# A change to a kernel

A Trainium2 kernel in raw Bass. Each change is traced through the code before it is run; then its result is given, and at the end why.

## The inputs

From the reference program:

~~~python
kernel_name = 'mk_lm_tower_d2_tok_ids1024_r4_e3ac26'
~~~

The reference program's inputs, by name, type and shape:

~~~text
x: int32 [2, 1024]
L0_tok_emb_table: float32 [64, 179]
L0_tok_proj_w: float32 [77, 2112]
L0_tok_proj_b: float32 [77]
L0_tok_window: float32 [64]
L0_attn_gamma: float32 [256]
L0_attn_beta: float32 [256]
L0_attn_f_in_w: float32 [1024, 256]
L0_attn_f_conv_w: float32 [512, 1, 4]
L0_attn_f_conv_b: float32 [512]
L0_attn_f_xproj_w: float32 [48, 512]
L0_attn_f_dt_w: float32 [512, 16]
L0_attn_f_dt_b: float32 [512]
L0_attn_f_A_log: float32 [512, 16]
L0_attn_f_D: float32 [512]
L0_attn_f_out_w: float32 [256, 512]
L0_attn_b_in_w: float32 [1024, 256]
L0_attn_b_conv_w: float32 [512, 1, 4]
L0_attn_b_conv_b: float32 [512]
L0_attn_b_xproj_w: float32 [48, 512]
L0_attn_b_dt_w: float32 [512, 16]
L0_attn_b_dt_b: float32 [512]
L0_attn_b_A_log: float32 [512, 16]
L0_attn_b_D: float32 [512]
L0_attn_b_out_w: float32 [256, 512]
L0_ffn_W: float32 [256, 256]
L0_ffn_b: float32 [256]
L0_ffn_lora_down: float32 [4, 100]
L0_ffn_lora_up: float32 [50, 4]
L0_ffn_down_aux: float32 [100, 256]
L0_ffn_up_aux: float32 [256, 50]
L1_attn_wq: float32 [256, 256]
L1_attn_wk: float32 [256, 256]
L1_attn_wv: float32 [256, 256]
L1_ffn_w1: float32 [1024, 256]
L1_ffn_b1: float32 [1024]
L1_ffn_w2: float32 [256, 1024]
L1_ffn_b2: float32 [256]
~~~

## The kernel

This version passes the check below. Parts that the changes do not touch are left out, as marked.

~~~python
from contextlib import ExitStack
import concourse.bass as bass
from concourse import mybir
ALU = mybir.AluOpType
ACT = mybir.ActivationFunctionType
F32 = mybir.dt.float32
I32 = mybir.dt.int32
F16 = mybir.dt.float16
FP8 = mybir.dt.float8e4
AX_X = mybir.AxisListType.X
P = 128
BATCH, SEQ = 2, 1024
TOK = BATCH * SEQ
TILES = TOK // P
DM = 256
KD = DM // P
VOCAB = 64
NFFT = 64
FREQ = NFFT // 2 + 1
FRAMES = 1 + SEQ // NFFT
NFR = BATCH * FRAMES
EMB = int(DM * 0.7)
ENC = DM - EMB
DI = 2 * DM
MI = DI // P
NST = 16
RANK = 16
CHUNK = 512
CHUNKS_PER_SEQ = SEQ // CHUNK
STEP = 128
STEPS = CHUNK // STEP
# ... lines 32 to 35 left out
ONE = 1
RING = UNR
AHEAD = 2
BANK = 512
FR_BANK = BANK // (2 * FREQ)
FR_BANKS = -(-NFR // FR_BANK)
LOW = RANK + 2 * NST
BIAS_ROW, ZERO_ROW = 64, 96
HID = 4 * DM
MH = HID // P
UDIM, DDIM, LRANK = 50, 100, 4
QT = SEQ // P
SCALE = 1.0 / DM ** 0.5
PLAN = ([("lin", g) for g in range(4)] + [("qkv", 0), ("qkv", 1), ("attn", 0), ("qkv", 2), ("qkv", 3),
        ("attn", 1)] + [("mlp", g) for g in range(4)])
ROUNDS = [s for s in PLAN if s[0] != "attn"]
CHUNKS = [(b, d, h) for b in range(BATCH) for d, h in ((0, 0), (0, 1), (1, 1), (1, 0))]
NCH = len(CHUNKS)
def opens_pass(c):
# ... lines 55 to 61 stand in the diff
        def sb(name, shape, dt=F32, where=ctx):
            return where.enter_context(nc.sbuf_tensor(name, shape, dt))
        def sem(name):
# ... lines 65 to 73 left out
        psum = ctx.enter_context(nc.psum_tensor("psum", [P, 8, BANK], F32))
        bank = [psum[:, i, :] for i in range(8)]
        mamba = ExitStack()
        normT = sb("normT", [P, KD, TOK], where=mamba)
        in_w = sb("in_w", [P, 2, KD, 2 * DI], where=mamba)
# ... lines 79 to 85 left out
        affine = sb("affine", [P, 2, KD], where=mamba)
# ... lines 87 to 99 left out
        u_s = sb("u_s", [P, 2, MI, CHUNK], where=mamba)
        z_s = sb("z_s", [P, 2, MI, CHUNK], where=mamba)
        dt_s = sb("dt_s", [P, 2, MI, CHUNK], where=mamba)
        dtu_s = sb("dtu_s", [P, 2, MI, CHUNK], where=mamba)
        u_pre = sb("u_pre", [P, MI, CHUNK + 4], where=mamba)
# ... lines 105 to 115 left out
        state = sb("state", [P, UNR, MI, CHUNK], where=mamba)
        b_bc = sb("b_bc", [P, 2, CHUNK], where=mamba)
        c_bc = sb("c_bc", [P, 2, CHUNK], where=mamba)
        carry = sb("carry", [P, NST, MI], where=mamba)
        gated = sb("gated", [P, MI, CHUNK], where=mamba)
# ... lines 121 to 152 stand in the diff
        v = sb("v", [P, BATCH, SEQ // P, DM], where=tail)
        probs = sb("probs", [P, 2, SEQ], where=tail)
        probsT = sb("probsT", [P, 2, SEQ // P, P], where=tail)
        peak = sb("peak", [P, 2], where=tail)
        neg_peak = sb("neg_peak", [P, 2], where=tail)
        total = sb("total", [P, 2], where=tail)
        inv_total = sb("inv_total", [P, 2], where=tail)
        hid_q = sb("hid_q", [P, 2, MH, CHUNK], FP8, where=tail)
        mlp_q = sb("mlp_q", [P, 2, 2 * DM], F16, where=tail)
# ... lines 162 to 188 left out
        z_projected = sem("z_projected")
# ... lines 190 to 200 left out
        dt_ready = sem("dt_ready")
# ... lines 202 to 210 left out
        y_ready = sem("y_ready")
        y_gated = sem("y_gated")
        out_projected = sem("out_projected")
        resid_added = sem("resid_added")
        stored = sem("stored")
        tail_early = sem("tail_early")
        tail_late = sem("tail_late")
        lora_done = sem("lora_done")
        lora_copied = sem("lora_copied")
        lin_w_ready = sem("lin_w_ready")
        quantised = sem("quantised")
# ... lines 222 to 243 left out
        hid_done = sem("hid_done")
        hid_ready = sem("hid_ready")
        mlp_done = sem("mlp_done")
# ... lines 247 to 253 stand in the diff
        zero_row = row_w[ZERO_ROW:ZERO_ROW + 1, 0, :].bitcast(mybir.dt.bfloat16)
        U_BANK, Z_BANK = bank[4], bank[5]
        decay = bank[6:8]
        def chunk_start(c):
            b, _, h = CHUNKS[c]
            return b * SEQ + h * CHUNK
        def step_at(c, j):
            return j * STEP if CHUNKS[c][1] == 0 else j * -STEP + (STEPS - 1) * STEP
        def at(off, n):
            return bass.ds(off, n)
        def build_diag(eng, c):
            d = CHUNKS[c][1]
            if c > 0:
                eng.wait_ge(conv_done, STEPS * c)
# ... lines 268 to 276 left out
        def xt_users(eng, r):
            kind, g = ROUNDS[r]
# ... lines 279 to 284 left out
        def attns_before(r):
            at_ = PLAN.index(ROUNDS[r])
# ... lines 287 to 289 left out
        def _(sp):
            for dst, src in ((frame_ids[:, :], g("frame_ids")), (vocab_row[:, :], g("vocab_row")),
                             (dft[:, :], g("dft")), (window[:, :], g("window"))):
                sp.dma_start(dst, src).then_inc(frames_loaded, 16)
            for dst, src in ((proj_w[:, :, :], g("proj_w")), (enc[NFR:NFR + 1, :], g("proj_b")),
                             (ids[:, :], g("ids").to_broadcast([VOCAB, TOK])),
                             (vocab_col[:, :], g("vocab_col")),
                             (table[:, :], g("table")), (interp[:, :], g("interp"))):
                sp.dma_start(dst, src).then_inc(front_loaded, 16)
            sp.dma_start(ident[:, :], g("ident")).then_inc(mamba_loaded, 16)
            sp.dma_start(affine[:, 0, :], g("gamma")).then_inc(mamba_loaded, 16)
            sp.dma_start(affine[:, 1, :], g("beta")).then_inc(mamba_loaded, 16)
            for d, n in enumerate("fb"):
                sp.dma_start(in_w[:, d, :, :], g(n + "_in_w").rearrange("(k p) n -> p k n", p=P)).then_inc(mamba_loaded, 16)
                sp.dma_start(conv_w[:, d, :, :], g(n + "_conv_w").rearrange("(m p) k -> p m k", p=P)).then_inc(mamba_loaded, 16)
                sp.dma_start(row_w[BIAS_ROW:BIAS_ROW + 1, d, :], g(n + "_conv_b")).then_inc(mamba_loaded, 16)
                sp.dma_start(xp_w[:, d, :, :], g(n + "_xproj_w").rearrange("(m p) n -> p m n", p=P)).then_inc(mamba_loaded, 16)
                sp.dma_start(row_w[0:LOW + 1, d, :], g(n + "_dt_w")).then_inc(mamba_loaded, 16)
                sp.dma_start(a_neg[:, d, :, :], g(n + "_A_log").rearrange("p (n m) -> p n m", m=MI)).then_inc(mamba_loaded, 16)
                sp.dma_start(d_skip[:, d, :], g(n + "_D")).then_inc(mamba_loaded, 16)
                sp.dma_start(out_w[:, d, :, :], g(n + "_out_w").rearrange("(m p) n -> p m n", p=P)).then_inc(mamba_loaded, 16)
            def load_state(c, j, q):
                n = UNR * j + q
                for i, (dst, loaded, used) in enumerate(((b_bc, b_loaded, drive_ready),
                                                         (c_bc, c_loaded, weighted_ready))):
                    sp.wait_ge(used, NST * c + n - 2 + 1 + AHEAD)
                    sp.dma_start(dst[:, q % 2, :],
                                 bc_dram[slot_of(c), at(n + NST * i, 1), :].to_broadcast([P, CHUNK])
                                 ).then_inc(loaded[q % 2], 16)
            for c in range(NCH):
                sp.wait_ge(bc_stored, 16 * STEPS * (c + 1) + ONE)
                with sp.Fori(0, STEPS) as j:
                    load_state(c, j, 0)
                    load_state(c, j, 1)
                    load_state(c, j, 2)
                    load_state(c, j, 3)
            sp.wait_ge(z_projected, STEPS * NCH)
            for dst, src in ((up_aux[:, :], g("up_aux")), (down_aux[:, :], g("down_aux")),
                             (lora_down[:, :], g("lora_down")), (lora_up[:, :], g("lora_up")),
                             (lin_w[:, :, :], g("lin_w").rearrange("(k p) n -> p k n", p=P)),
# ... lines 330 to 343 stand in the diff
                sp.dma_start(o[:, 2 * h:2 * h + 2, :], resid[:, 2 * h:2 * h + 2, :]).then_inc(stored, 16)
            sp.wait_ge(stored, 16 * (TILES // 2))
        @block.gpsimd
        def _(pool):
            for i, credit in enumerate((scanned, weighted_ready, drive_ready)):
                pool.memset(credits[:, i:i + 1], 0.0).then_inc(credit, AHEAD)
            pool.memset(credits[:, 3:4], 0.0).then_inc(reduced, RING)
            for i, credit in enumerate((transposed, norm_copied, low_copied, z_gated, u_gated, dt_ready,
                                        dt_projected, bc_stored)):
                pool.memset(credits[:, 4 + i:5 + i], 0.0).then_inc(credit, ONE)
# ... lines 354 to 362 left out
            def make_dtu(c, j):
                s, off = slot_of(c), step_at(c, j)
                pool.wait_ge(dt_ready, STEPS * c + j + 1 + ONE)
                pool.wait_ge(u_gated, STEPS * c + j + 1 + ONE)
                pool.tensor_tensor(dtu_s[:, s, :, at(off, STEP)], dt_s[:, s, :, at(off, STEP)],
                                   u_s[:, s, :, at(off, STEP)], ALU.mult).then_inc(dtu_ready, 1)
            def drive(c, j, q):
# ... lines 370 to 372 left out
                pool.tensor_tensor(state[:, q, :, :], dtu_s[:, slot_of(c), :, :],
                                   b_bc[:, q % 2, :].unsqueeze(1).to_broadcast([P, MI, CHUNK]),
                                   ALU.mult).then_inc(drive_ready, 1)
            def body(c, j, first):
                drive(c, j, 0)
                drive(c, j, 1)
                if c + 1 < NCH and not first:
# ... lines 380 to 382 left out
            with pool.Fori(0, STEPS) as j:
                make_dtu(0, j)
            pool.wait_ge(transposed, GROUPS + ONE)
            for c in range(NCH):
                pool.wait_ge(dtu_ready, STEPS * (c + 1))
                body(c, 0, first=True)
                with pool.Fori(1, STEPS) as j:
# ... lines 390 to 399 stand in the diff
                    for t in range(4 * g_, 4 * g_ + 4):
# ... lines 401 to 406 stand in the diff
                    for w, dst in enumerate((qT, kT)):
                        pool.wait_ge(rope_mul, 8 * g_ + 4 * (w + 1))
                        pool.tensor_tensor(dst[:, b, 0, at_:at_ + CHUNK], rope[:, w, 0, :], rope[:, w, 1, :],
                                           ALU.add).then_inc(rope_add, 1)
                        pool.tensor_tensor(dst[:, b, 1, at_:at_ + CHUNK], rope[:, w, 2, :], rope[:, w, 3, :],
                                           ALU.subtract).then_inc(rope_add, 1)
        @block.tensor
        def _(pe):
            pe.wait_ge(frame_ready, 2)
            for f in range(NFR):
                k, r = divmod(f, FR_BANK)
                mm = pe.matmul(bank[k][0:VOCAB, 2 * FREQ * r:2 * FREQ * (r + 1)], frame_hot[:, f, :],
                               dft_win[:, :], start=True, stop=True)
                if r == FR_BANK - 1 or f == NFR - 1:
                    mm.then_inc(spectrum_ready, 1)
            pe.wait_ge(mag_ready, 1)
            pe.wait_ge(front_loaded, 16 * FRONT_LOADS)
            for f in range(FREQ):
                mm = pe.matmul(bank[5][0:NFR, 0:ENC], mag[:, :, f], proj_w[:, f, :],
                               start=(f == 0), stop=(f == FREQ - 1))
            mm.then_inc(enc_ready, 1)
            pe.wait_ge(enc_copied, 1)
            pe.wait_ge(mamba_loaded, 16 * MAMBA_LOADS)
            def embed(i):
                pe.wait_ge(hot_ready, i + 1)
                pe.wait_ge(interp_ready, i + 1)
                for p in range(GRP):
                    pe.matmul(bank[p][:, 0:EMB], group_hot[:, p, :], table[:, :], start=True, stop=True)
                    mm = pe.matmul(bank[p][:, EMB:DM], interp_group[:, p, :], enc[:, :], start=True, stop=True)
                mm.then_inc(embedded, 1)
            def transpose_group(i):
                pe.wait_ge(norm_copied, i + ONE)
                for p in range(GRP):
                    pe.wait_ge(norm_ready, GRP * i + p + 1)
                    for k in range(KD):
                        mm = pe.transpose(bank[6 + p // 2][:, (p % 2) * DM + k * P:(p % 2) * DM + (k + 1) * P],
                                          norm2[:, p, k * P:(k + 1) * P], ident[:, :])
                mm.then_inc(transposed, 1)
# ... lines 445 to 448 left out
            def project(c, j, dst, first):
                d = CHUNKS[c][1]
                tok = chunk_start(c) + step_at(c, j)
                for m in range(MI):
                    for k in range(KD):
                        mm = pe.matmul(dst[:, m * STEP:(m + 1) * STEP],
                                       in_w[:, d, k, first + m * P:first + (m + 1) * P],
                                       normT[:, k, at(tok, STEP)], start=(k == 0), stop=(k == KD - 1))
                return mm
            def project_u(c, j):
                pe.wait_ge(low_copied, STEPS * c + j + ONE)
                project(c, j, U_BANK, 0).then_inc(u_projected, 1)
            def project_z(c, j):
                pe.wait_ge(dt_ready, STEPS * c + j + ONE)
                project(c, j, Z_BANK, DI).then_inc(z_projected, 1)
            def convolve(c, j):
                s, d = STEPS * c + j, CHUNKS[c][1]
                pe.wait_ge(u_copied, s + 1)
                off = step_at(c, j)
                for m in range(MI):
# ... lines 469 to 471 left out
                    for k in range(4):
                        shift = k if d == 0 else 3 - k
                        mm = pe.matmul(U_BANK[:, m * STEP:(m + 1) * STEP], diag[:, m, k, :],
                                       u_pre[:, m, at(off + shift, STEP)], start=False, stop=(k == 3))
                mm.then_inc(conv_done, 1)
            def x_project(c, j):
                s, d = STEPS * c + j, CHUNKS[c][1]
                pe.wait_ge(u_gated, s + 1 + ONE)
                for m in range(MI):
                    mm = pe.matmul(U_BANK[0:LOW, 0:STEP], xp_w[:, d, m, :],
                                   u_s[:, slot_of(c), m, at(step_at(c, j), STEP)],
                                   start=(m == 0), stop=(m == MI - 1))
                mm.then_inc(x_projected, 1)
            def dt_project(c, j):
                s, d = STEPS * c + j, CHUNKS[c][1]
                pe.wait_ge(low_copied, s + 1 + ONE)
                pe.wait_ge(z_gated, s + 1 + ONE)
                for m in range(MI):
                    mm = pe.matmul(Z_BANK[:, m * STEP:(m + 1) * STEP], row_w[0:LOW + 1, d, m * P:(m + 1) * P],
                                   low[0:LOW + 1, :], start=True, stop=True)
                mm.then_inc(dt_projected, 1)
            def reduce_state(c, j, q):
                pe.wait_ge(weighted_ready, NST * c + UNR * j + q + 1 + AHEAD)
                for m in range(MI):
# ... lines 496 to 505 stand in the diff
                            mm = pe.matmul(dst[:, r * DM:(r + 1) * DM], gated[:, m, t * P:(t + 1) * P],
                                           out_w[:, d, m, :], start=(m == 0), stop=(m == MI - 1))
                    mm.then_inc(out_projected, 1)
# ... lines 509 to 511 left out
            pe.wait_ge(norm_copied, 1 + ONE)
            project_u(0, 0)
            def start_step(j, groups):
# ... lines 515 to 518 left out
                if groups > 0:
                    project_u(0, j + 1)
                if groups > 1:
                    pe.wait_ge(embed_used, j + 2)
                    embed(j + 2)
                if groups > 0:
                    transpose_group(j + 1)
            with pe.Fori(0, GROUPS - 2) as j:
                start_step(j, groups=2)
            start_step(GROUPS - 2, groups=1)
            start_step(GROUPS - 1, groups=0)
            pe.wait_ge(norm_copied, GROUPS + ONE)
            def open_sums(c):
                pe.wait_ge(resid_added, 2 * c)
                for m in range(MI):
                    pe.matmul(bank[m][:, :], zero_row[:, 0:P], zero_row[:, 0:BANK], start=True, stop=False,
                              skip_group_check=True)
            def ahead(c, j, last):
                return (c + 2, 0) if last else (c + 1, j + 1)
            def body(c, j, first=False, last=False):
                nc_, nj = ahead(c, j, last)
# ... lines 540 to 546 stand in the diff
                reduce_state(c, j, 0)
                if more:
                    dt_project(c + 1, j)
                if nc_ < NCH:
                    project_u(nc_, nj)
                reduce_state(c, j, 1)
                if last:
                    reduce_state(c, j, 2)
                    reduce_state(c, j, 3)
                    if nc_ < NCH:
                        pe.wait_ge(diag_ready, nc_ // CHUNKS_PER_SEQ + 1)
                        pe.wait_ge(edge_ready, nc_ + 1)
                if nc_ < NCH:
                    convolve(nc_, nj)
                if not last:
                    reduce_state(c, j, 2)
                if nc_ < NCH:
# ... lines 564 to 591 stand in the diff
                    pe.wait_ge(xt_copied, 2 * r)
                pe.wait_ge(probs_ready, attns_before(r))
                for k in range(KD):
                    for t in range(4):
                        mm = pe.transpose(bank[k][:, t * P:(t + 1) * P], norm4[:, t, k * P:(k + 1) * P], ident[:, :])
                    mm.then_inc(xt_transposed, 1)
            def token_major(dsts, x_, w_, n, done, halves=range(2)):
                for h in halves:
                    for t in range(2):
                        for k in range(n):
                            mm = pe.matmul(dsts[h][:, t * DM:(t + 1) * DM],
                                           x_[:, k, (2 * h + t) * P:(2 * h + t + 1) * P], w_[:, k, :],
                                           start=(k == 0), stop=(k == n - 1))
                    mm.then_inc(done, 1)
            def attend_scores(a):
# ... lines 607 to 610 left out
                for c0 in range(0, keys, BANK):
                    n = min(BANK, keys - c0)
                    for k in range(KD):
                        mm = pe.matmul(bank[2 * (a % 2) + c0 // BANK][:, 0:n], qT[:, b, k, i * P:(i + 1) * P],
                                       kT[:, b, k, c0:c0 + n], start=(k == 0), stop=(k == KD - 1))
                mm.then_inc(scores_done, 1)
            def attend_values(a):
# ... lines 618 to 620 left out
                for h in range(-(-n // 4)):
# ... lines 622 to 624 left out
                    for t in range(4 * h, min(4 * h + 4, n)):
                        mm = pe.transpose(bank[4 + past % 2][:, (t % 4) * P:(t % 4 + 1) * P],
                                          probs[:, a % 2, t * P:(t + 1) * P], ident[:, :])
                    mm.then_inc(probs_transposed, 1)
# ... lines 629 to 631 left out
                    pe.wait_ge(attn_added, a - 1)
                pe.wait_ge(probs_copied, copies_before(a + 1))
                for t in range(n):
# ... lines 635 to 641 stand in the diff
                    if r < len(ROUNDS) and attns_before(r) == attns_before(r - 1):
                        transpose_norm(r)
                if kind != "attn":
                    pe.wait_ge(xt_copied, 2 * (r + 1))
                    x_ = xT[:, r % 2, :, :]
                    r += 1
                if kind == "lin":
# ... lines 649 to 651 left out
                    token_major(bank[2:4], x_, lin_w, KD, lin_done, [0])
                    transpose_next()
                    token_major(bank[2:4], x_, lin_w, KD, lin_done, [1])
# ... lines 655 to 660 stand in the diff
                        pe.wait_ge(rope_mul, 8 * g_)
                        pe.wait_ge(v_copied, 2 * g_)
                    for w, weight in enumerate((wq, wk)):
                        for m in range(KD):
                            for k in range(KD):
                                mm = pe.matmul(bank[4 + 2 * w + m], weight[:, k, m * P:(m + 1) * P], x_[:, k, :],
                                               start=(k == 0), stop=(k == KD - 1))
                            mm.then_inc(qk_done, 1)
                    transpose_next()
                    token_major(bank[2:4], x_, wv, KD, v_done)
# ... lines 671 to 680 left out
                if kind == "mlp":
                    if g_ == 0:
                        pe.wait_ge(attn_added, 2 * QT)
                        pe.wait_ge(quantised, 2)
                    for m in range(MH):
# ... lines 686 to 690 left out
                        for k in range(KD):
                            mm = pe.matmul(bank[2 + n % 4], w1[:, k, m * P:(m + 1) * P], x_[:, k, :],
                                           start=(k == 0), stop=(k == KD - 1))
                        mm.then_inc(hid_done, 1)
# ... lines 695 to 697 left out
                    token_major(bank[6:8], hid_q[:, g_ % 2, :, :], w2_q, MH, mlp_done)
        @block.scalar
        def _(act):
            for k in range(FR_BANKS):
                n = min(FR_BANK, NFR - k * FR_BANK)
                act.wait_ge(spectrum_ready, k + 1)
                act.activation(squares[:, k * FR_BANK:k * FR_BANK + n, :],
                               bank[k][0:VOCAB, 0:n * 2 * FREQ].rearrange("p (f c) -> p f c", c=2 * FREQ),
# ... lines 706 to 709 left out
            def cut_interp(i):
                act.copy(interp_group[:, :, :], interp[:, at(i * GRP * P, GRP * P)].rearrange("p (t n) -> p t n", t=GRP)
# ... lines 712 to 716 left out
            def deviation(round_):
                act.wait_ge(norm_step, NORM_STEPS * round_ + 2 * GRP)
                act.activation(std[:, :], meanvar[:, :, 1], ACT.Sqrt, bias=eps[:, 0:1]).then_inc(std_ready, 1)
            def copy_group(i):
                act.wait_ge(transposed, i + 1 + ONE)
                for k in range(KD):
                    ins = act.activation(normT[:, k, at(i * GRP * P, GRP * P)].rearrange("p (b t n) -> p b t n", b=2, t=2),
                                         psum[:, 6:8, :].rearrange("p b (t k n) -> p k b t n", t=2, k=KD)[:, k],
# ... lines 725 to 728 left out
            deviation(0)
            deviation(1)
            copy_group(0)
            def open_edge(c):
                d = CHUNKS[c][1]
                if c > 0:
                    act.wait_ge(conv_done, STEPS * c)
                    act.wait_ge(u_copied, STEPS * c)
                new = u_pre[:, :, 0:3] if d == 0 else u_pre[:, :, CHUNK:CHUNK + 3]
                old = u_pre[:, :, CHUNK:CHUNK + 3] if d == 0 else u_pre[:, :, 0:3]
                act.copy(new, zeros[:, :, :] if opens_pass(c) else old).then_inc(edge_ready, 1)
            def copy_u(c, j):
                s, d = STEPS * c + j, CHUNKS[c][1]
                act.wait_ge(u_projected, s + 1)
                act.copy(u_pre[:, :, at(step_at(c, j) + (3 if d == 0 else 0), STEP)],
                         U_BANK[:, :].rearrange("p (m t) -> p m t", m=MI)).then_inc(u_copied, 1)
            def tanh_z(c, j):
                act.wait_ge(z_projected, STEPS * c + j + 1)
                act.activation(z_s[:, slot_of(c), :, at(step_at(c, j), STEP)],
                               Z_BANK[:, :].rearrange("p (m t) -> p m t", m=MI), ACT.Tanh).then_inc(z_tanh, 1)
            def tanh_u(c, j):
                act.wait_ge(conv_done, STEPS * c + j + 1)
                act.activation(u_s[:, slot_of(c), :, at(step_at(c, j), STEP)],
                               U_BANK[:, :].rearrange("p (m t) -> p m t", m=MI), ACT.Tanh).then_inc(u_tanh, 1)
            def store_step(c, j):
                act.wait_ge(low_copied, STEPS * c + j + 1 + ONE)
                act.dma_start(bc_dram[slot_of(c), :, at(step_at(c, j), STEP)],
                             low[RANK:LOW, :]).then_inc(bc_stored, 16)
            def exp_dt(c, j):
                s = STEPS * c + j
                dst = dt_s[:, slot_of(c), :, at(step_at(c, j), STEP)]
                act.wait_ge(dt_projected, s + 1 + ONE)
                act.activation(dst, Z_BANK[:, :].rearrange("p (m t) -> p m t", m=MI), ACT.Abs).then_inc(dt_soft, 1)
                act.wait_ge(dt_soft, 3 * s + 1)
                act.sem_inc(wait_carrier, 1)
                act.activation(dst, dst, ACT.Exp, scale=-1.0).then_inc(dt_soft, 1)
            def log_dt(c, j):
                s = STEPS * c + j
                dst = dt_s[:, slot_of(c), :, at(step_at(c, j), STEP)]
                act.wait_ge(dt_soft, 3 * s + 2)
                act.sem_inc(wait_carrier, 1)
                act.activation(dst, dst, ACT.Ln, bias=1.0).then_inc(dt_soft, 1)
# ... lines 771 to 774 left out
                    act.wait_ge(scanned, MI * (NST * c + n) + m - 1 + AHEAD)
                    act.activation(decay[m % 2], dt_s[:, slot_of(c), m, :], ACT.Exp,
                                   scale=a_neg[:, d, at(n, 1), m]).then_inc(decay_ready, 1)
# ... lines 778 to 797 stand in the diff
                start_step(j, groups=2)
            start_step(GROUPS - 2, groups=1)
            start_step(GROUPS - 1, groups=0)
            def body(c, j, first=False, last=False):
                more = c + 1 < NCH
                decays(c, j, 0)
                if more:
                    if first:
                        act.wait_ge(y_gated, MI * c)
                    tanh_u(c + 1, j)
                    tanh_z(c + 1, j)
# ... lines 809 to 813 left out
                if last:
                    if c + 2 < NCH:
                        open_edge(c + 2)
                        copy_u(c + 2, 0)
                elif more:
                    copy_u(c + 1, j + 1)
                decays(c, j, 3)
                if more:
                    log_dt(c + 1, j)
            open_edge(1)
            copy_u(1, 0)
            for c in range(NCH):
                act.wait_ge(dt_ready, STEPS * (c + 1) + ONE)
# ... lines 827 to 839 stand in the diff
            def copy_norm(r):
                if r >= 2:
                    xt_users(act, r - 2)
                for k in range(KD):
                    act.wait_ge(xt_transposed, 2 * r + k + 1)
                    act.copy(xT[:, r % 2, k, :], bank[k]).then_inc(xt_copied, 1)
# ... lines 846 to 855 left out
            def copy_probs(a):
# ... lines 857 to 859 left out
                for h in range(-(-n // 4)):
# ... lines 861 to 863 left out
                    act.copy(probsT[:, a % 2, 4 * h:4 * h + m, :],
                             bank[4 + past % 2][:, 0:m * P].rearrange("p (t q) -> p t q", t=m)).then_inc(probs_copied, 1)
# ... lines 866 to 868 left out
            for kind, g_ in PLAN:
                if kind != "attn":
                    r += 1
                    if r < len(ROUNDS):
# ... lines 873 to 875 left out
                if kind == "qkv":
                    b = g_ // 2
                    for h in range(2):
                        act.wait_ge(v_done, 2 * g_ + h + 1)
                        t0 = 4 * (g_ % 2) + 2 * h
                        act.copy(v[:, b, t0:t0 + 2, :],
                                 bank[2 + h].rearrange("p (t d) -> p t d", t=2)).then_inc(v_copied, 1)
                if kind == "attn":
                    exp_scores(QT * g_)
                    exp_scores(QT * g_ + 1)
                    for a in range(QT * g_, QT * (g_ + 1)):
                        copy_probs(a)
                        if a + 2 < QT * (g_ + 1):
# ... lines 889 to 894 stand in the diff
                            copy_norm(r)
                        act.wait_ge(hid_done, n + 1)
                        if m == 0 and g_ >= 2:
                            act.wait_ge(mlp_done, 2 * (g_ - 1))
                        act.activation(hid_q[:, g_ % 2, m, :], bank[2 + n % 4], ACT.Relu, bias=b1[:, m:m + 1],
                                       saturate=False).then_inc(hid_ready, 1)
        @block.vector
        def _(dve):
            dve.wait_ge(frames_loaded, 16 * FRAME_LOADS)
            dve.tensor_tensor(frame_hot[:, :, :], frame_ids[:, :].unsqueeze(2).to_broadcast([NFFT, NFR, VOCAB]),
                              vocab_row[:, :].unsqueeze(1).to_broadcast([NFFT, NFR, VOCAB]),
# ... lines 906 to 920 left out
            dve.tensor_copy(enc[0:NFR, :], bank[5][0:NFR, 0:ENC]).then_inc(enc_copied, 1)
            def normalise(src, dst, round_, done):
                base = NORM_STEPS * round_
                for p in range(GRP):
                    dve.bn_stats(stats[:, p, :], src[p]).then_inc(norm_step, 1)
# ... lines 926 to 932 left out
                for p in range(GRP):
                    dve.tensor_scalar(dst[p], src[p], meanvar[:, p, 0:1], rstd[:, p:p + 1], ALU.subtract,
# ... lines 935 to 937 left out
            def first_norm(i):
                normalise([bank[p][:, 0:DM] for p in range(GRP)], [norm1[:, p, :] for p in range(GRP)], 2 * i,
                          norm1_ready)
                dve.wait_ge(norm1_ready, GRP * (i + 1))
                dve.tensor_tensor(resid[:, at(i * GRP, GRP), :], psum[:, 0:GRP, 0:DM], norm1[:, :, :],
                                  ALU.add).then_inc(embed_used, 1)
            def second_norm(i):
                dve.wait_ge(transposed, i + ONE)
# ... lines 946 to 949 left out
            first_norm(0)
# ... lines 951 to 953 left out
            def gate_z(c, j):
                dve.wait_ge(z_tanh, STEPS * c + j + 1)
# ... lines 956 to 958 left out
            def gate_u(c, j):
                dve.wait_ge(u_tanh, STEPS * c + j + 1)
# ... lines 961 to 963 left out
            def copy_low(c, j):
                s = STEPS * c + j
                dve.wait_ge(x_projected, s + 1)
                dve.wait_ge(dt_projected, s + ONE)
                dve.wait_ge(bc_stored, 16 * s + ONE)
                dve.tensor_copy(low[0:LOW, :], U_BANK[0:LOW, 0:STEP]).then_inc(low_copied, 1)
            def finish_dt(c, j):
                s = STEPS * c + j
                dve.wait_ge(dt_soft, 3 * s + 3)
                dt = dt_s[:, slot_of(c), :, at(step_at(c, j), STEP)]
                dve.scalar_tensor_tensor(out=dt, in0=psum_step(Z_BANK), scalar=0.0, in1=dt, op0=ALU.max,
                                         op1=ALU.add).then_inc(dt_ready, 1)
            def scan(c, j, q, between=None):
# ... lines 977 to 987 left out
                if opens_pass(c):
                    end = 0 if back else CHUNK - 1
# ... lines 990 to 996 left out
                dve.tensor_tensor(state[:, q, :, :], state[:, q, :, :],
                                  c_bc[:, q % 2, :].unsqueeze(1).to_broadcast([P, MI, CHUNK]),
                                  ALU.mult).then_inc(weighted_ready, 1)
            def take_y(c):
                s, d = slot_of(c), CHUNKS[c][1]
                dve.wait_ge(reduced, NST * (c + 1) + RING)
                if c > 0:
                    dve.wait_ge(out_projected, 2 * c)
                for m in range(MI):
                    dve.scalar_tensor_tensor(out=gated[:, m, :], in0=u_s[:, s, m, :], scalar=d_skip[:, d, m:m + 1],
                                             in1=bank[m][:, :], op0=ALU.mult, op1=ALU.add).then_inc(y_ready, 1)
# ... lines 1008 to 1015 stand in the diff
                    r = tiles_of(chunk_start(c) // P + 2 * w, 2)
                    dve.tensor_tensor(r, r, src[:, :], ALU.add).then_inc(resid_added, 1)
            def start_step(j, groups):
                if groups > 0:
# ... lines 1020 to 1033 stand in the diff
            start_step(GROUPS - 1, groups=0)
            def body(c, j, first=False, last=False):
                more = c + 1 < NCH
                if first and c > 0:
# ... lines 1038 to 1044 stand in the diff
                scan(c, j, 1, between=(c + 1, j) if more else None)
                if last and c + 2 < NCH and opens_pass(c + 2):
                    build_diag(dve, c + 2)
                scan(c, j, 2)
                scan(c, j, 3)
                if more:
                    finish_dt(c + 1, j)
            for c in range(NCH):
                dve.wait_ge(weighted_ready, NST * c + AHEAD)
                body(c, 0, first=True)
# ... lines 1055 to 1063 stand in the diff
                    dve.wait_ge(lin_added, 2 * (g_ + 1))
                if kind == "mlp":
                    dve.wait_ge(attn_added, 4 * (g_ + 1))
                for t in range(4):
                    dve.bn_stats(stats4[:, t, :], resid[:, 4 * g_ + t, :]).then_inc(tail_stats, 1)
                for t in range(4):
                    dve.wait_ge(tail_stats, 8 * r + t + 1)
                    dve.bn_aggr(meanvar4[:, t, :], stats4[:, t, :]).then_inc(tail_stats, 1)
                dve.wait_ge(tail_std, r + 1)
                dve.reciprocal(rstd4[:, :], std4[:, :]).then_inc(tail_rstd, 1)
                dve.wait_ge(tail_rstd, r + 1)
                if r > 0:
                    dve.wait_ge(xt_transposed, 2 * r)
                for t in range(4):
                    dve.tensor_scalar(norm4[:, t, :], resid[:, 4 * g_ + t, :], meanvar4[:, t, 0:1],
                                      rstd4[:, t:t + 1], ALU.subtract, ALU.mult).then_inc(tail_norm, 1)
            def peaks(a):
# ... lines 1081 to 1084 left out
                dve.tensor_tensor(d_, d_, mask[:, :], ALU.add).then_inc(scores_step, 1)
                dve.wait_ge(scores_step, 3 * a + 1)
                dve.reduce_max(peak[:, a % 2:a % 2 + 1], s_[:, 0:keys], AX_X).then_inc(scores_step, 1)
                dve.wait_ge(scores_step, 3 * a + 2)
                if a >= 2:
                    dve.wait_ge(probs_ready, a - 1)
# ... lines 1091 to 1105 stand in the diff
                        dve.wait_ge(lin_done, 2 * g_ + h + 1)
                        dve.wait_ge(bias_added, 4 * g_ + 2 * h + 2)
                        x_ = tiles_of(4 * g_ + 2 * h, 2)
                        dve.tensor_tensor(x_, x_, bank[2 + h], ALU.add).then_inc(lin_added, 1)
                if kind == "qkv":
                    c0 = (g_ % 2) * CHUNK
                    for w in range(2):
                        if g_ > 0:
                            dve.wait_ge(rope_add, 4 * (g_ - 1) + 2 * (w + 1))
                        for n, (half, turn) in enumerate(((0, cos), (1, sin), (1, cos), (0, sin))):
                            dve.wait_ge(qk_done, 4 * g_ + 2 * w + 1 + max(half, n > 0))
                            dve.tensor_tensor(rope[:, w, n, :], bank[4 + 2 * w + half], turn[:, c0:c0 + CHUNK],
                                              ALU.mult).then_inc(rope_mul, 1)
                if kind == "attn":
                    dve.wait_ge(tail_late, 16 * LATE_LOADS)
                    peaks(QT * g_)
                    peaks(QT * g_ + 1)
                    for a in range(QT * g_, QT * (g_ + 1)):
# ... lines 1124 to 1129 left out
                        dve.scalar_tensor_tensor(out=resid[:, a, :], in0=bank[6 + a % 2][:, 0:DM],
                                                 scalar=inv_total[:, a % 2:a % 2 + 1], in1=resid[:, a, :],
                                                 op0=ALU.mult, op1=ALU.add).then_inc(attn_added, 1)
                if kind == "mlp":
                    for h in range(2):
# ... lines 1135 to 1138 left out
                        dve.tensor_tensor(mlp_q[:, h, :].rearrange("p (t d) -> p t d", t=2),
                                          bank[6 + h].rearrange("p (t d) -> p t d", t=2),
                                          b2_q[:, :].unsqueeze(1).to_broadcast([P, 2, DM]),
# ... lines 1142 to 1145 left out
def constants():
# ... lines 1147 to 1150 left out
    dft = np.concatenate([np.cos(turn), np.sin(turn)], 1).astype(np.float32)
# ... lines 1152 to 1164 left out
    return {
# ... lines 1166 to 1168 left out
        "cos": np.cos(angle).astype(np.float32), "sin": np.sin(angle).astype(np.float32),
        "mask": np.where(k > q, np.float32(-3e38), np.float32(0)).astype(np.float32),
# ... lines 1171 to 1227 left out
~~~

## The check

Each version is built for the chip and then run in the instruction-level simulator with its race detector on. The run must end, and the outputs must be finite and agree with the reference within bounds. A version can fail by a data race, a semaphore race, a deadlock, NaN or inf, wrong values, a read of memory that it has not written, or a refusal by the build. The simulator fills memory that was never written with NaN and refuses most reads of bytes that still belong to an earlier tile.

## Change 1, to the kernel above

~~~diff
--- before.py
+++ after.py
@@ -55,7 +55,7 @@
     return c % CHUNKS_PER_SEQ == 0
 def slot_of(c):
     return c % 2
-def tower(nc, x, out, stop_after=None):
+def tower(nc, x, out):
     g = x.__getitem__
     ctx = ExitStack()
     with ctx:
@@ -121,32 +121,32 @@
         bc_dram = nc.dram_tensor("bc_scratch", [2, 2 * NST, CHUNK], F32, kind="Internal").ap()
         mamba.close()
         tail = ctx.enter_context(ExitStack())
-        w1 = sb("w1", [P, KD, HID], where=tail)
+        stats4 = sb("stats4", [P, 4, 6], where=tail)
+        meanvar4 = sb("meanvar4", [P, 4, 2], where=tail)
+        std4 = sb("std4", [P, 4], where=tail)
+        rstd4 = sb("rstd4", [P, 4], where=tail)
+        norm4 = sb("norm4", [P, 4, DM], where=tail)
+        xT = sb("xT", [P, 2, KD, CHUNK], where=tail)
+        lora1 = sb("lora1", [LRANK, DM], where=tail)
+        lora2 = sb("lora2", [UDIM, DM], where=tail)
         cos = sb("cos", [P, SEQ], where=tail)
         sin = sb("sin", [P, SEQ], where=tail)
         wq = sb("wq", [P, KD, DM], where=tail)
         wk = sb("wk", [P, KD, DM], where=tail)
-        wv = sb("wv", [P, KD, DM], where=tail)
         lin_w = sb("lin_w", [P, KD, DM], where=tail)
         up_aux = sb("up_aux", [UDIM, DM], where=tail)
         down_aux = sb("down_aux", [DDIM, DM], where=tail)
         lora_down = sb("lora_down", [DDIM, LRANK], where=tail)
         lora_up = sb("lora_up", [LRANK, UDIM], where=tail)
         lin_b = sb("lin_b", [P, DM], where=tail)
+        w1 = sb("w1", [P, KD, HID], where=tail)
+        wv = sb("wv", [P, KD, DM], where=tail)
         b1 = sb("b1", [P, MH], where=tail)
         b2 = sb("b2", [P, DM], where=tail)
         w2 = sb("w2", [P, MH, DM], where=tail)
         mask = sb("mask", [P, P], where=tail)
         w2_q = sb("w2_q", [P, MH, DM], FP8, where=tail)
         b2_q = sb("b2_q", [P, DM], F16, where=tail)
-        lora1 = sb("lora1", [LRANK, DM], where=tail)
-        lora2 = sb("lora2", [UDIM, DM], where=tail)
-        stats4 = sb("stats4", [P, 4, 6], where=tail)
-        meanvar4 = sb("meanvar4", [P, 4, 2], where=tail)
-        std4 = sb("std4", [P, 4], where=tail)
-        rstd4 = sb("rstd4", [P, 4], where=tail)
-        norm4 = sb("norm4", [P, 4, DM], where=tail)
-        xT = sb("xT", [P, 2, KD, CHUNK], where=tail)
         rope = sb("rope", [P, 2, 4, CHUNK], where=tail)
         qT = sb("qT", [P, BATCH, KD, SEQ], where=tail)
         kT = sb("kT", [P, BATCH, KD, SEQ], where=tail)
@@ -247,7 +247,7 @@
         mlp_rounded = sem("mlp_rounded")
         mlp_added = sem("mlp_added")
         FRAME_LOADS, FRONT_LOADS = 4, 6
-        EARLY_LOADS, LATE_LOADS = 14, 2
+        EARLY_LOADS, LATE_LOADS = 10, 6
         MAMBA_LOADS = 3 + 2 * 8
         NORM_STEPS = 2 * GRP + 1
         WEIGHT_STEPS = 4 + 2
@@ -330,14 +330,14 @@
                              (lin_b[:, :], g("lin_b").to_broadcast([P, DM])),
                              (wq[:, :, :], g("wq").rearrange("(k p) n -> p k n", p=P)),
                              (wk[:, :, :], g("wk").rearrange("(k p) n -> p k n", p=P)),
-                             (wv[:, :, :], g("wv").rearrange("(k p) n -> p k n", p=P)),
-                             (cos[:, :], g("cos")), (sin[:, :], g("sin")),
-                             (w1[:, :, :], g("w1").rearrange("(k p) n -> p k n", p=P)),
-                             (b1[:, :], g("b1")), (b2[:, :], g("b2").to_broadcast([P, DM]))):
+                             (cos[:, :], g("cos")), (sin[:, :], g("sin"))):
                 sp.dma_start(dst, src).then_inc(tail_early, 16)
             sp.wait_ge(resid_added, 2 * NCH)
-            sp.dma_start(mask[:, :], g("mask")).then_inc(tail_late, 16)
-            sp.dma_start(w2[:, :, :], g("w2").rearrange("(m p) n -> p m n", p=P)).then_inc(tail_late, 16)
+            for dst, src in ((wv[:, :, :], g("wv").rearrange("(k p) n -> p k n", p=P)), (mask[:, :], g("mask")),
+                             (b1[:, :], g("b1")), (b2[:, :], g("b2").to_broadcast([P, DM])),
+                             (w1[:, :, :], g("w1").rearrange("(k p) n -> p k n", p=P)),
+                             (w2[:, :, :], g("w2").rearrange("(m p) n -> p m n", p=P))):
+                sp.dma_start(dst, src).then_inc(tail_late, 16)
             o = out.rearrange("(t p) d -> p t d", p=P)
             for h in range(TILES // 2):
                 sp.wait_ge(mlp_added, h + 1)
@@ -390,10 +390,7 @@
                     body(c, j, first=False)
                 if c + 1 < NCH:
                     make_dtu(c + 1, STEPS - 1)
-            pool.wait_ge(resid_added, 2 * NCH)
             pool.wait_ge(tail_early, 16 * EARLY_LOADS)
-            pool.wait_ge(tail_late, 16 * LATE_LOADS)
-            pool.tensor_copy(b2_q[:, :], b2[:, :]).then_inc(quantised, 1)
             for r, (kind, g_) in enumerate(ROUNDS):
                 if kind == "lin":
                     pool.wait_ge(tail_norm, 4 * (r + 1))
@@ -401,6 +398,8 @@
                         pool.tensor_tensor(resid[:, t, :], resid[:, t, :], lin_b[:, :],
                                            ALU.add).then_inc(bias_added, 1)
                 if kind == "lin" and g_ == 3:
+                    pool.wait_ge(tail_late, 16 * LATE_LOADS)
+                    pool.tensor_copy(b2_q[:, :], b2[:, :]).then_inc(quantised, 1)
                     pool.tensor_copy(w2_q[:, :, :], w2[:, :, :], saturate=False).then_inc(quantised, 1)
                 if kind == "qkv":
                     b, at_ = g_ // 2, (g_ % 2) * CHUNK
@@ -496,10 +495,10 @@
                     mm = pe.matmul(bank[m][:, :], ident[:, :], state[:, q, m, :],
                                    start=False, stop=False, skip_group_check=True)
                 mm.then_inc(reduced, 1)
-            def out_project(c):
+            def out_project(c, dsts):
                 d = CHUNKS[c][1]
                 pe.wait_ge(y_gated, MI * (c + 1))
-                for w, dst in enumerate(bank[0:2]):
+                for w, dst in enumerate(dsts):
                     for r in range(2):
                         t = 2 * w + r
                         for m in range(MI):
@@ -540,7 +539,7 @@
                 more = c + 1 < NCH
                 if first:
                     if c > 0:
-                        out_project(c - 1)
+                        out_project(c - 1, bank[0:2])
                     open_sums(c)
                 if more:
                     x_project(c + 1, j)
@@ -564,28 +563,35 @@
                     project_z(nc_, nj)
                 if not last:
                     reduce_state(c, j, 3)
+            def lora_first():
+                pe.wait_ge(tail_early, 16 * EARLY_LOADS)
+                pe.wait_ge(dt_ready, STEPS * NCH + ONE)
+                pe.matmul(bank[4][0:LRANK, 0:DM], lora_down[:, :], down_aux[:, :], start=True,
+                          stop=True).then_inc(lora_done, 1)
+            def lora_second():
+                pe.wait_ge(lora_copied, 1)
+                pe.matmul(bank[5][0:UDIM, 0:DM], lora_up[:, :], lora1[:, :], start=True,
+                          stop=True).then_inc(lora_done, 1)
+            def lora_third():
+                pe.wait_ge(lora_copied, 2)
+                for k in range(KD):
+                    mm = pe.matmul(bank[4][:, k * DM:(k + 1) * DM], lora2[:, k * P:(k + 1) * P], up_aux[:, :],
+                                   start=True, stop=True)
+                mm.then_inc(lora_done, 1)
             project_u(1, 0)
             pe.wait_ge(edge_ready, 2)
             convolve(1, 0)
             project_z(1, 0)
             for c in range(NCH):
                 body(c, 0, first=True)
+                if c == NCH - 1:
+                    lora_first()
                 with pe.Fori(1, STEPS - 1) as j:
                     body(c, j)
+                if c == NCH - 1:
+                    lora_second()
                 body(c, STEPS - 1, last=True)
-            out_project(NCH - 1)
-            pe.wait_ge(tail_early, 16 * EARLY_LOADS)
-            pe.wait_ge(resid_added, 2 * NCH)
-            pe.matmul(bank[2][0:LRANK, 0:DM], lora_down[:, :], down_aux[:, :], start=True,
-                      stop=True).then_inc(lora_done, 1)
-            pe.wait_ge(lora_copied, 1)
-            pe.matmul(bank[3][0:UDIM, 0:DM], lora_up[:, :], lora1[:, :], start=True,
-                      stop=True).then_inc(lora_done, 1)
-            pe.wait_ge(lora_copied, 2)
-            for k in range(KD):
-                mm = pe.matmul(bank[4][:, k * DM:(k + 1) * DM], lora2[:, k * P:(k + 1) * P], up_aux[:, :],
-                               start=True, stop=True)
-            mm.then_inc(lora_done, 1)
+            lora_third()
             def transpose_norm(r):
                 pe.wait_ge(tail_norm, 4 * (r + 1))
                 if r > 0:
@@ -635,7 +641,9 @@
                     mm = pe.matmul(bank[6 + a % 2][:, 0:DM], probsT[:, a % 2, t, :], v[:, b, t, :],
                                    start=(t == 0), stop=(t == n - 1))
                 mm.then_inc(attended, 1)
+            pe.wait_ge(y_ready, MI * NCH)
             transpose_norm(0)
+            out_project(NCH - 1, bank[6:8])
             r = 0
             for kind, g_ in PLAN:
                 def transpose_next():
@@ -655,6 +663,7 @@
                 if kind == "qkv":
                     if g_ == 0:
                         pe.wait_ge(lin_added, 8)
+                        pe.wait_ge(tail_late, 16 * LATE_LOADS)
                     elif g_ == 2:
                         pe.wait_ge(attn_added, QT)
                     if g_ > 0:
@@ -778,20 +787,20 @@
             act.wait_ge(weights_ready, WEIGHT_STEPS)
             open_edge(0)
             def start_step(j, groups):
-                tanh_u(0, j)
-                tanh_z(0, j)
                 if groups > 0:
                     deviation(2 * j + 2)
                 if groups > 1:
                     act.wait_ge(embedded, j + 2)
                     cut_interp(j + 2)
+                tanh_u(0, j)
+                tanh_z(0, j)
                 store_step(0, j)
                 exp_dt(0, j)
                 if groups > 0:
                     copy_u(0, j + 1)
+                    deviation(2 * j + 3)
                 log_dt(0, j)
                 if groups > 0:
-                    deviation(2 * j + 3)
                     copy_group(j + 1)
             copy_u(0, 0)
             with act.Fori(0, GROUPS - 2) as j:
@@ -827,13 +836,12 @@
                 body(c, 0, first=True)
                 with act.Fori(1, STEPS - 1) as j:
                     body(c, j)
+                if c == NCH - 1:
+                    act.wait_ge(lora_done, 1)
+                    act.copy(lora1[:, :], bank[4][0:LRANK, 0:DM]).then_inc(lora_copied, 1)
                 body(c, STEPS - 1, last=True)
-            act.wait_ge(resid_added, 2 * NCH)
-            act.wait_ge(tail_early, 16 * EARLY_LOADS)
-            act.wait_ge(lora_done, 1)
-            act.copy(lora1[:, :], bank[2][0:LRANK, 0:DM]).then_inc(lora_copied, 1)
             act.wait_ge(lora_done, 2)
-            act.copy(lora2[:, :], bank[3][0:UDIM, 0:DM]).then_inc(lora_copied, 1)
+            act.copy(lora2[:, :], bank[5][0:UDIM, 0:DM]).then_inc(lora_copied, 1)
             def tail_deviation(r):
                 act.wait_ge(tail_stats, 8 * (r + 1))
                 act.activation(std4[:, :], meanvar4[:, :, 1], ACT.Sqrt, bias=eps[:, 0:1]).then_inc(tail_std, 1)
@@ -889,6 +897,8 @@
                             exp_scores(a + 2)
                     copy_norm(r)
                 if kind == "mlp":
+                    if g_ == 0:
+                        act.wait_ge(tail_late, 16 * LATE_LOADS)
                     for m in range(MH):
                         n = MH * g_ + m
                         if m == MH - 1 and r < len(ROUNDS):
@@ -1008,8 +1018,8 @@
                 for m in range(MI):
                     dve.wait_ge(y_ready, MI * c + m + 1)
                     dve.tensor_tensor(gated[:, m, :], gated[:, m, :], z_s[:, s, m, :], ALU.mult).then_inc(y_gated, 1)
-            def add_out(c):
-                for w, src in enumerate(bank[0:2]):
+            def add_out(c, srcs):
+                for w, src in enumerate(srcs):
                     dve.wait_ge(out_projected, 2 * c + w + 1)
                     if c + w > 0:
                         dve.wait_ge(resid_added, 2 * c + w)
@@ -1020,14 +1030,14 @@
                     dve.wait_ge(embedded, j + 2)
                 if groups > 1:
                     find_hot(j + 2)
+                if groups > 0:
+                    first_norm(j + 1)
                 gate_u(0, j)
                 gate_z(0, j)
-                if groups > 0:
-                    first_norm(j + 1)
                 copy_low(0, j)
-                finish_dt(0, j)
                 if groups > 0:
                     second_norm(j + 1)
+                finish_dt(0, j)
             with dve.Fori(0, GROUPS - 2) as j:
                 start_step(j, groups=2)
             start_step(GROUPS - 2, groups=1)
@@ -1038,7 +1048,7 @@
                     take_y(c - 1)
                 scan(c, j, 0)
                 if first and c > 0:
-                    add_out(c - 1)
+                    add_out(c - 1, bank[0:2])
                 if more:
                     gate_u(c + 1, j)
                     gate_z(c + 1, j)
@@ -1055,9 +1065,6 @@
                 with dve.Fori(1, STEPS - 1) as j:
                     body(c, j)
                 body(c, STEPS - 1, last=True)
-            take_y(NCH - 1)
-            add_out(NCH - 1)
-            dve.wait_ge(resid_added, 2 * NCH)
             def tail_normalise(r):
                 kind, g_ = ROUNDS[r]
                 if kind == "qkv":
@@ -1091,15 +1098,19 @@
                 dve.tensor_scalar(neg_peak[:, a % 2:a % 2 + 1], peak[:, a % 2:a % 2 + 1], -SCALE, None,
                                   ALU.mult).then_inc(scores_step, 1)
             tail_normalise(0)
+            take_y(NCH - 1)
+            dve.wait_ge(tail_early, 16 * EARLY_LOADS)
             dve.wait_ge(lora_done, 3)
-            dve.wait_ge(tail_early, 16 * EARLY_LOADS)
             dve.tensor_tensor(lin_w[:, :, :], lin_w[:, :, :], bank[4].rearrange("p (k n) -> p k n", k=KD),
                               ALU.add).then_inc(lin_w_ready, 1)
+            tail_normalise(1)
+            add_out(NCH - 1, bank[6:8])
+            dve.wait_ge(resid_added, 2 * NCH)
             r = 0
             for kind, g_ in PLAN:
                 if kind != "attn":
                     r += 1
-                    if r < len(ROUNDS):
+                    if 2 <= r < len(ROUNDS):
                         tail_normalise(r)
                 if kind == "lin":
                     for h in range(2):
~~~

### Trace

1. The diff, in order.
- `tower` loses `stop_after`.
- Tail SBUF is reordered: `stats4` … `xT`, `lora1`, `lora2` move to the front; `w1`, `wv` move behind `lin_b`.
- `EARLY_LOADS, LATE_LOADS` go from 14, 2 to 10, 6.
- SP: `wv`, `b1`, `b2`, `w1` move from `tail_early` to `tail_late`.
- Pool: the waits on `resid_added` and `tail_late` leave the start of the tail; the `b2_q` copy and the `tail_late` wait move to lin round 3.
- PE: `out_project(c, dsts)`; the LoRA matmuls become `lora_first` (bank 4), `lora_second` (bank 5), `lora_third` (bank 4), placed inside and after the last chunk; the last `out_project` goes to banks 6 and 7, after `transpose_norm(0)`; a `tail_late` wait is added at qkv 0.
- ACT: `start_step` is reordered; the `lora1` copy moves before the last body and reads bank 4; the `lora2` copy reads bank 5; a `tail_late` wait is added at mlp 0.
- DVE: `add_out(c, srcs)`; `start_step` is reordered; `take_y(NCH - 1)`, `tail_normalise(1)` and `add_out(NCH - 1, ...)` are rearranged around the `lin_w` update.

2. Load counts. Early: `up_aux`, `down_aux`, `lora_down`, `lora_up`, `lin_w`, `lin_b`, `wq`, `wk`, `cos`, `sin`, which is 10. Late: `wv`, `mask`, `b1`, `b2`, `w1`, `w2`, which is 6. Both constants match.

3. Do the early buffers overlay live mamba data? `normT` is 2 * 2048 * 4 = 16384 bytes per partition and `in_w` is another 16384, so 32768 bytes are dead once `z_projected` reaches 32. The tail prefix is: stats and rstd group 96 + 32 + 16 + 16 = 160; `norm4` 4096 (4256); `xT` 8192 (12448); `lora1` and `lora2` 2048 (14496); `cos` and `sin` 8192 (22688); `wq`, `wk`, `lin_w` 6144 (28832); `up_aux` and `down_aux` 2048 (30880); `lora_down` 16, `lora_up` 200, `lin_b` 1024, giving 32120. That fits in the dead region. `w1` straddles the boundary, but its load stands behind `sp.wait_ge(resid_added, 2 * NCH)`.

4. Does bank 4 still hold live data at `lora_first`? The last U_BANK reader is `copy_low(7, 3)`, which `dt_project(7, 3)` waits for through `low_copied`, and `finish_dt(7, 3)` follows it. The line `pe.wait_ge(dt_ready, STEPS * NCH + ONE)` covers all of these, for bank 5 too.

5. When can `lora_first` get past `pe.wait_ge(tail_early, 16 * EARLY_LOADS)`? It stands on the PE queue after `body(7, 0, first=True)` and before `with pe.Fori(1, STEPS - 1)`. The wait needs 160, that is, all ten early DMAs. Those DMAs are issued by SP only, and on SP they come after the complete loop `for c in range(NCH):` with its four `load_state` calls per trip, chunk 7 included. Previously the same wait stood after PE's whole chunk loop.

6. What does SP need to finish chunk 7's loads? For state n, `sp.wait_ge(used, NST * c + n - 2 + 1 + AHEAD)` with NST 16, c 7, AHEAD 2 asks `drive_ready` and `weighted_ready` for 112 + n + 1. The last load, n = 15, asks for 128. Both semaphores start with 2 credits from Pool's memsets, so 126 real increments are needed: states up to n = 13 of chunk 7 must have been driven and weighted.

7. How far can Pool and DVE go while PE stands at `lora_first`? Four `load_state` calls per j with `n = UNR * j + q`, and STEPS = 4 for NST = 16, give UNR = 4, so `state` has four slots. In `body(7, 0)` PE reduces q = 0, 1, 2, 3: states 0 to 3 of chunk 7. `reduced` then counts 112 + 4 real increments plus RING = 4 credits.

8. Is reuse of a `state` slot tied to `reduced`? The first lines of `drive` are left out. What is printed is `pool.memset(credits[:, 3:4], 0.0).then_inc(reduced, RING)`, a credit of exactly the four slots, and `reduce_state` ending in `mm.then_inc(reduced, 1)`. `drive(c, j, q)` writes `state[:, q, :, :]`, so driving n = 8 overwrites slot 0, where n = 4 stands. That must follow PE's reduction of n = 4, or the kernel that passes would race on slot 0. States 4 to 7 can be driven and weighted, and n = 8 cannot.

9. The counts in that stalled condition. `drive_ready` reaches at most 112 + 8 + 2 = 122, and `weighted_ready` likewise. SP's load n = 9 asks for 122 and may be issued; load n = 10 asks for 123 and stops. SP waits for Pool's drive of n = 8; Pool waits for PE's reduction of n = 4, which belongs to `body(7, 1)`; PE stands at `tail_early`; `tail_early` waits for SP to leave its loop. The ring is closed.

10. Can anything break the ring? The Trainium skill's architecture page says that each engine has its own instruction stream and that engines synchronise only through semaphores. SP therefore cannot jump its blocked wait, and the reorder window that the skill gives TensorE only pulls weight loads forward. Every DMA with `.then_inc(tail_early, 16)` in print is in that one SP loop, and all ten early destinations are there. No credit memset of `tail_early` is printed; Pool's credit list names `scanned`, `weighted_ready`, `drive_ready`, `reduced`, `transposed` and similar semaphores. The `z_projected` wait is no obstacle, because chunk 7's projections come during chunk 6, but SP does not reach it.

11. Remaining places, briefly. The last chunk is (1, 1, 0), tiles 8 to 11, so `tail_normalise(0)` and `tail_normalise(1)` on tiles 0 to 7 read finished `resid`. Pool's bias add waits for `tail_norm`, and round 2 comes after `dve.wait_ge(resid_added, 2 * NCH)`. `transpose_norm(0)` overwrites banks 0 and 1 only after `pe.wait_ge(y_ready, MI * NCH)`, when `take_y` has read them. Banks 6 and 7 are free of `decay` by then, since every weighted state precedes the last reductions and `y_gated` follows them.

12. ACT's `lora1` copy before the last body waits for `lora_done` 1, which `lora_first` alone gives, so ACT also stops there. It adds to the stall and does not cause it. In the reordered `start_step`, the second `deviation` now precedes `log_dt`, and DVE's `second_norm` precedes `finish_dt`. Parts of `second_norm` are left out, so that order is not fully decided; any fault there would have to be met earlier to matter.

13. Weighing. The SBUF overlay, the bank reuse and the load counts hold. The wait for `tail_early` inside chunk 7 depends on DMAs queued behind loads that need PE's later reductions of that same chunk. This occurs on every schedule, with no race or bad value printed before it. The forecast is a hang during the last chunk.

Verdict before the run: it deadlocks (chance of passing: 3 in 100).

### Result

The version deadlocked.

~~~text
DeadlockException: Deadlock detected!
simulate(): machine quiescent with 6 timeline(s) still parked — deadlock:
  Core 0: PL waits for PE, PE waits for SP, SP waits for PL.
  The program has branches, so an instruction said to be still to come may never run.
  Core 0: PL is stuck at I-1414 (TensorTensor, kernel.py:373): reduced (Sem150) is 120 and must be >= 121. PE I-4708 (Matmult, kernel.py:495) would add 1, but comes 8 instructions after I-4693, where PE is stuck; 7 more instructions would add to it.
  Core 0: PE is stuck at I-4693 (EventSemaphore, just before kernel.py:569): tail_early (Sem156) is 0 and must be >= 160. SP I-774 (DMACopy, kernel.py:334) would add 16, but comes 11 instructions after I-12624, where SP is stuck; 9 more instructions would add to it.
  Core 0: SP is stuck at I-12624 (FusedRegOps, just before kernel.py:316): drive_ready (Sem146) is 122 and must be >= 123. PL I-1414 (TensorTensor, kernel.py:373) adds 1 on each pass of its loop, and PL is stuck in that loop at I-1414; 3 more instructions would add to it.
  Core 0: ACT is stuck at I-13029 (FusedRegOps, just before kernel.py:785): scanned (Sem147) is 482 and must be >= 483. DVE I-11687 (TensorScalarPtr, kernel.py:996) adds 1 on each pass of its loop, and DVE is stuck in that loop at I-13196; 31 more instructions would add to it.
  Core 0: DVE is stuck at I-13196 (FusedRegOps, just before kernel.py:996): drive_ready (Sem146) is 122 and must be >= 123. PL I-1414 (TensorTensor, kernel.py:373) adds 1 on each pass of its loop, and PL is stuck in that loop at I-1414; 3 more instructions would add to it.
~~~

## Trying a fix

Steps 5 to 9 found it: PE waits for tail_early (0 of 160), SP for drive_ready (122 of 123), Pool for reduced (120 of 121). SP must issue the ten early DMAs once z_projected reaches 32, before chunk 7's state loads; that keeps lora_first inside chunk 7.

~~~diff
--- before.py
+++ after.py
@@ -317,5 +317,5 @@
                                  bc_dram[slot_of(c), at(n + NST * i, 1), :].to_broadcast([P, CHUNK])
                                  ).then_inc(loaded[q % 2], 16)
-            for c in range(NCH):
+            def load_chunk(c):
                 sp.wait_ge(bc_stored, 16 * STEPS * (c + 1) + ONE)
                 with sp.Fori(0, STEPS) as j:
@@ -324,4 +324,6 @@
                     load_state(c, j, 2)
                     load_state(c, j, 3)
+            for c in range(NCH - 1):
+                load_chunk(c)
             sp.wait_ge(z_projected, STEPS * NCH)
             for dst, src in ((up_aux[:, :], g("up_aux")), (down_aux[:, :], g("down_aux")),
@@ -333,4 +335,5 @@
                              (cos[:, :], g("cos")), (sin[:, :], g("sin"))):
                 sp.dma_start(dst, src).then_inc(tail_early, 16)
+            load_chunk(NCH - 1)
             sp.wait_ge(resid_added, 2 * NCH)
             for dst, src in ((wv[:, :, :], g("wv").rearrange("(k p) n -> p k n", p=P)), (mask[:, :], g("mask")),
~~~

PE issues project_z(7, 3) in body(6, 2), without needing a chunk 7 load, so z_projected reaches 32 and the early DMAs can run before SP enters chunk 7. Their destinations end within the 32768 bytes that normT and in_w leave dead, and the counts stay ten and six. The risk is a race in the overlay or a fault in the rearranged tail, which the hang had hidden. The printed waits appear to cover both. Chance of passing: 85 in 100.

The patched version passed the check.

The run confirms that the hang is gone and no fault shows behind it, though no chip ran it. It cures the fault, with the change kept. The cause's "SP must issue" is too strong: another queue could issue the loads. Nor must they precede all of chunk 7's loads, since n = 9 could still be issued. Chunk 7's `bc_stored` wait already implied `z_projected` 32, so only the issue order changes.

## Why change 1 failed

The rule comes from the code and the message: a queue runs in order, and a wait cannot be met by work queued behind its own dependants. The Trainium skill's architecture page gives each engine its own stream, synchronised only by semaphores, so a chip would hang too. Before the change, PE's wait stood after its whole chunk loop, when PE owed nothing to SP's loads.

The trace in hindsight. The forecast was right, and steps 5 to 9 decided it.

Step 12 is false: "so ACT also stops there". ACT is parked earlier, in the `Fori` before that copy, at `scanned` 482 needing 483.

Step 10 is false in "chunk 7's projections come during chunk 6": `project_z(7, 0)` comes in the last body of chunk 5, the other three in chunk 6. The conclusion stands.

Step 8 inferred `drive`'s wait, whose lines are left out, from printed ones; the message settles it. The left-out parts of `second_norm` in step 12 were an open doubt; the patched version keeps those reorderings and passed.

To carry over. When a wait moves earlier, find which queue issues the work that meets it and count whether that queue can reach that work while the waiting engine stands still, including any ring credits that the engine itself returns.
